# Pair-product tower: quad-field packing with 32-row half blocks, a six-slot field ring, two-group reduction and half-adds on the Pool engine

A Trainium2 kernel in raw Bass, reviewed for correctness before it was run.

## The reference

~~~python
import numpy as np
import jax
import jax.numpy as jnp
def _softmax(x, axis=-1):
    return jax.nn.softmax(x, axis=axis)
def _gelu(x):
    return jax.nn.gelu(x, approximate=True)
def _silu(x):
    return jax.nn.silu(x)
def _sigmoid(x):
    return jax.nn.sigmoid(x)
def _layernorm(x, axis=-1, eps=1e-05):
    m = jnp.mean(x, axis=axis, keepdims=True)
    v = jnp.var(x, axis=axis, keepdims=True)
    return (x - m) / jnp.sqrt(v + eps)
def _scatter_add(tgt, idx, src, axis=0):
    return tgt.at[idx].add(src)
def _segment_sum(src, seg, n):
    return jax.ops.segment_sum(src, seg, n)
kernel_name = 'mk_dlrm_tower_d1_rec_r8_87b1d5'
def setup_inputs(seed: int=0):
    np.random.seed(seed)
    _w = jnp.asarray
    def _rec_inputs():
        import jax
        import jax.numpy as jnp
        _tk = jax.random.key(seed)
        dense_ctx = jax.random.normal(jax.random.fold_in(_tk, 190), (512, 16), jnp.float32)
        ids = jnp.stack([jax.random.randint(jax.random.fold_in(_tk, 200 + f), (512,), 0, v, jnp.int32) for f, v in enumerate([12500, 1250, 1000, 1000, 1250, 1000, 1000, 12500, 1000, 125000, 1250, 1250, 1000, 1250, 1250, 125000, 12500, 12500, 125000, 12500, 1000, 1250, 1250, 1000, 1250, 1000, 12500, 1250, 1000, 12500, 1250, 1000, 1250, 1250, 1000, 1000, 1000, 1250, 1250, 1250])], axis=1)
        tbl_0 = 0.05 * jax.random.normal(jax.random.fold_in(_tk, 500 + 0), (12500, 64), jnp.float32)
        tbl_1 = 0.05 * jax.random.normal(jax.random.fold_in(_tk, 500 + 1), (1250, 64), jnp.float32)
        tbl_2 = 0.05 * jax.random.normal(jax.random.fold_in(_tk, 500 + 2), (1000, 64), jnp.float32)
        tbl_3 = 0.05 * jax.random.normal(jax.random.fold_in(_tk, 500 + 3), (1000, 64), jnp.float32)
        tbl_4 = 0.05 * jax.random.normal(jax.random.fold_in(_tk, 500 + 4), (1250, 64), jnp.float32)
        tbl_5 = 0.05 * jax.random.normal(jax.random.fold_in(_tk, 500 + 5), (1000, 64), jnp.float32)
        tbl_6 = 0.05 * jax.random.normal(jax.random.fold_in(_tk, 500 + 6), (1000, 64), jnp.float32)
        tbl_7 = 0.05 * jax.random.normal(jax.random.fold_in(_tk, 500 + 7), (12500, 64), jnp.float32)
        tbl_8 = 0.05 * jax.random.normal(jax.random.fold_in(_tk, 500 + 8), (1000, 64), jnp.float32)
        tbl_9 = 0.05 * jax.random.normal(jax.random.fold_in(_tk, 500 + 9), (125000, 64), jnp.float32)
        tbl_10 = 0.05 * jax.random.normal(jax.random.fold_in(_tk, 500 + 10), (1250, 64), jnp.float32)
        tbl_11 = 0.05 * jax.random.normal(jax.random.fold_in(_tk, 500 + 11), (1250, 64), jnp.float32)
        tbl_12 = 0.05 * jax.random.normal(jax.random.fold_in(_tk, 500 + 12), (1000, 64), jnp.float32)
        tbl_13 = 0.05 * jax.random.normal(jax.random.fold_in(_tk, 500 + 13), (1250, 64), jnp.float32)
        tbl_14 = 0.05 * jax.random.normal(jax.random.fold_in(_tk, 500 + 14), (1250, 64), jnp.float32)
        tbl_15 = 0.05 * jax.random.normal(jax.random.fold_in(_tk, 500 + 15), (125000, 64), jnp.float32)
        tbl_16 = 0.05 * jax.random.normal(jax.random.fold_in(_tk, 500 + 16), (12500, 64), jnp.float32)
        tbl_17 = 0.05 * jax.random.normal(jax.random.fold_in(_tk, 500 + 17), (12500, 64), jnp.float32)
        tbl_18 = 0.05 * jax.random.normal(jax.random.fold_in(_tk, 500 + 18), (125000, 64), jnp.float32)
        tbl_19 = 0.05 * jax.random.normal(jax.random.fold_in(_tk, 500 + 19), (12500, 64), jnp.float32)
        tbl_20 = 0.05 * jax.random.normal(jax.random.fold_in(_tk, 500 + 20), (1000, 64), jnp.float32)
        tbl_21 = 0.05 * jax.random.normal(jax.random.fold_in(_tk, 500 + 21), (1250, 64), jnp.float32)
        tbl_22 = 0.05 * jax.random.normal(jax.random.fold_in(_tk, 500 + 22), (1250, 64), jnp.float32)
        tbl_23 = 0.05 * jax.random.normal(jax.random.fold_in(_tk, 500 + 23), (1000, 64), jnp.float32)
        tbl_24 = 0.05 * jax.random.normal(jax.random.fold_in(_tk, 500 + 24), (1250, 64), jnp.float32)
        tbl_25 = 0.05 * jax.random.normal(jax.random.fold_in(_tk, 500 + 25), (1000, 64), jnp.float32)
        tbl_26 = 0.05 * jax.random.normal(jax.random.fold_in(_tk, 500 + 26), (12500, 64), jnp.float32)
        tbl_27 = 0.05 * jax.random.normal(jax.random.fold_in(_tk, 500 + 27), (1250, 64), jnp.float32)
        tbl_28 = 0.05 * jax.random.normal(jax.random.fold_in(_tk, 500 + 28), (1000, 64), jnp.float32)
        tbl_29 = 0.05 * jax.random.normal(jax.random.fold_in(_tk, 500 + 29), (12500, 64), jnp.float32)
        tbl_30 = 0.05 * jax.random.normal(jax.random.fold_in(_tk, 500 + 30), (1250, 64), jnp.float32)
        tbl_31 = 0.05 * jax.random.normal(jax.random.fold_in(_tk, 500 + 31), (1000, 64), jnp.float32)
        tbl_32 = 0.05 * jax.random.normal(jax.random.fold_in(_tk, 500 + 32), (1250, 64), jnp.float32)
        tbl_33 = 0.05 * jax.random.normal(jax.random.fold_in(_tk, 500 + 33), (1250, 64), jnp.float32)
        tbl_34 = 0.05 * jax.random.normal(jax.random.fold_in(_tk, 500 + 34), (1000, 64), jnp.float32)
        tbl_35 = 0.05 * jax.random.normal(jax.random.fold_in(_tk, 500 + 35), (1000, 64), jnp.float32)
        tbl_36 = 0.05 * jax.random.normal(jax.random.fold_in(_tk, 500 + 36), (1000, 64), jnp.float32)
        tbl_37 = 0.05 * jax.random.normal(jax.random.fold_in(_tk, 500 + 37), (1250, 64), jnp.float32)
        tbl_38 = 0.05 * jax.random.normal(jax.random.fold_in(_tk, 500 + 38), (1250, 64), jnp.float32)
        tbl_39 = 0.05 * jax.random.normal(jax.random.fold_in(_tk, 500 + 39), (1250, 64), jnp.float32)
        _rk = jax.random.fold_in(_tk, 7)
        W_top1 = 0.0354441 * jax.random.normal(jax.random.fold_in(_tk, 801), (796, 512), jnp.float32)
        W_top2 = 0.0441942 * jax.random.normal(jax.random.fold_in(_tk, 802), (512, 256), jnp.float32)
        W_top3 = 0.0625 * jax.random.normal(jax.random.fold_in(_tk, 803), (256, 1), jnp.float32)
        b_top1 = jnp.zeros((512,), jnp.float32)
        b_top2 = jnp.zeros((256,), jnp.float32)
        return (dense_ctx, ids, tbl_0, tbl_1, tbl_2, tbl_3, tbl_4, tbl_5, tbl_6, tbl_7, tbl_8, tbl_9, tbl_10, tbl_11, tbl_12, tbl_13, tbl_14, tbl_15, tbl_16, tbl_17, tbl_18, tbl_19, tbl_20, tbl_21, tbl_22, tbl_23, tbl_24, tbl_25, tbl_26, tbl_27, tbl_28, tbl_29, tbl_30, tbl_31, tbl_32, tbl_33, tbl_34, tbl_35, tbl_36, tbl_37, tbl_38, tbl_39, W_top1, b_top1, W_top2, b_top2, W_top3)
    dense_ctx, ids, tbl_0, tbl_1, tbl_2, tbl_3, tbl_4, tbl_5, tbl_6, tbl_7, tbl_8, tbl_9, tbl_10, tbl_11, tbl_12, tbl_13, tbl_14, tbl_15, tbl_16, tbl_17, tbl_18, tbl_19, tbl_20, tbl_21, tbl_22, tbl_23, tbl_24, tbl_25, tbl_26, tbl_27, tbl_28, tbl_29, tbl_30, tbl_31, tbl_32, tbl_33, tbl_34, tbl_35, tbl_36, tbl_37, tbl_38, tbl_39, W_top1, b_top1, W_top2, b_top2, W_top3 = _rec_inputs()
    def _L0_rec_setup():
        import jax, jax.numpy as jnp
        import numpy as np
        def _pair_indices(num_fields):
            i_idx, j_idx = np.triu_indices(num_fields, k=1)
            return (jnp.asarray(i_idx), jnp.asarray(j_idx))
        key = jax.random.key(seed)
        k1, k2 = jax.random.split(key)
        B, F, D = (256, 40, 64)
        P = F * (F - 1) // 2
        x = jax.random.normal(k1, (B, F, D), dtype=jnp.float32)
        W = jax.random.normal(k2, (P, D, D), dtype=jnp.float32) * (1.0 / np.sqrt(D))
        return {'x': x, 'W': W}
    _L0_rec_all = _L0_rec_setup()
    _L0_rec_in = {k: v for k, v in _L0_rec_all.items() if k in ('W',)}
    del _L0_rec_all
    return {'dense_ctx': dense_ctx, 'ids': ids, 'tbl_0': tbl_0, 'tbl_1': tbl_1, 'tbl_2': tbl_2, 'tbl_3': tbl_3, 'tbl_4': tbl_4, 'tbl_5': tbl_5, 'tbl_6': tbl_6, 'tbl_7': tbl_7, 'tbl_8': tbl_8, 'tbl_9': tbl_9, 'tbl_10': tbl_10, 'tbl_11': tbl_11, 'tbl_12': tbl_12, 'tbl_13': tbl_13, 'tbl_14': tbl_14, 'tbl_15': tbl_15, 'tbl_16': tbl_16, 'tbl_17': tbl_17, 'tbl_18': tbl_18, 'tbl_19': tbl_19, 'tbl_20': tbl_20, 'tbl_21': tbl_21, 'tbl_22': tbl_22, 'tbl_23': tbl_23, 'tbl_24': tbl_24, 'tbl_25': tbl_25, 'tbl_26': tbl_26, 'tbl_27': tbl_27, 'tbl_28': tbl_28, 'tbl_29': tbl_29, 'tbl_30': tbl_30, 'tbl_31': tbl_31, 'tbl_32': tbl_32, 'tbl_33': tbl_33, 'tbl_34': tbl_34, 'tbl_35': tbl_35, 'tbl_36': tbl_36, 'tbl_37': tbl_37, 'tbl_38': tbl_38, 'tbl_39': tbl_39, 'W_top1': W_top1, 'b_top1': b_top1, 'W_top2': W_top2, 'b_top2': b_top2, 'W_top3': W_top3, 'L0_rec_W': _L0_rec_in['W']}
def reference(dense_ctx, ids, tbl_0, tbl_1, tbl_2, tbl_3, tbl_4, tbl_5, tbl_6, tbl_7, tbl_8, tbl_9, tbl_10, tbl_11, tbl_12, tbl_13, tbl_14, tbl_15, tbl_16, tbl_17, tbl_18, tbl_19, tbl_20, tbl_21, tbl_22, tbl_23, tbl_24, tbl_25, tbl_26, tbl_27, tbl_28, tbl_29, tbl_30, tbl_31, tbl_32, tbl_33, tbl_34, tbl_35, tbl_36, tbl_37, tbl_38, tbl_39, W_top1, b_top1, W_top2, b_top2, W_top3, L0_rec_W):
    import jax
    import jax.numpy as jnp
    def _L0_rec_ref(x, W):
        import jax, jax.numpy as jnp
        import numpy as np
        def _pair_indices(num_fields):
            i_idx, j_idx = np.triu_indices(num_fields, k=1)
            return (jnp.asarray(i_idx), jnp.asarray(j_idx))
        B, F, D = x.shape
        i_idx, j_idx = _pair_indices(F)
        vi = x[:, i_idx, :]
        vj = x[:, j_idx, :]
        viW = jnp.einsum('bpd,pde->bpe', vi, W)
        out = jnp.einsum('bpe,bpe->bp', viW, vj)
        return out
    e = jnp.stack([tbl_0[ids[:, 0]], tbl_1[ids[:, 1]], tbl_2[ids[:, 2]], tbl_3[ids[:, 3]], tbl_4[ids[:, 4]], tbl_5[ids[:, 5]], tbl_6[ids[:, 6]], tbl_7[ids[:, 7]], tbl_8[ids[:, 8]], tbl_9[ids[:, 9]], tbl_10[ids[:, 10]], tbl_11[ids[:, 11]], tbl_12[ids[:, 12]], tbl_13[ids[:, 13]], tbl_14[ids[:, 14]], tbl_15[ids[:, 15]], tbl_16[ids[:, 16]], tbl_17[ids[:, 17]], tbl_18[ids[:, 18]], tbl_19[ids[:, 19]], tbl_20[ids[:, 20]], tbl_21[ids[:, 21]], tbl_22[ids[:, 22]], tbl_23[ids[:, 23]], tbl_24[ids[:, 24]], tbl_25[ids[:, 25]], tbl_26[ids[:, 26]], tbl_27[ids[:, 27]], tbl_28[ids[:, 28]], tbl_29[ids[:, 29]], tbl_30[ids[:, 30]], tbl_31[ids[:, 31]], tbl_32[ids[:, 32]], tbl_33[ids[:, 33]], tbl_34[ids[:, 34]], tbl_35[ids[:, 35]], tbl_36[ids[:, 36]], tbl_37[ids[:, 37]], tbl_38[ids[:, 38]], tbl_39[ids[:, 39]]], axis=1)
    z = _L0_rec_ref(e, L0_rec_W)
    z = z.reshape(z.shape[0], -1)
    h = jnp.concatenate([z, dense_ctx], axis=1)
    h = jnp.maximum(h @ W_top1 + b_top1, 0.0)
    h = jnp.maximum(h @ W_top2 + b_top2, 0.0)
    y = h @ W_top3
    return y
_drawn_inputs = setup_inputs
def setup_inputs(seed=0):
    import zlib
    import numpy as np
    out = dict(_drawn_inputs(seed))
    spreads = {'b_top1': (0.0, 0.1), 'b_top2': (0.0, 0.1)}
    factors = {'tbl_0': 2.694}
    for name, (base, spread) in spreads.items():
        noise = np.random.default_rng([zlib.crc32(name.encode()), seed]).standard_normal(out[name].shape)
        drawn = base * np.exp(spread * noise) if base else spread * noise
        out[name] = jnp.asarray(drawn.astype(out[name].dtype))
    for name, factor in factors.items():
        out[name] = (out[name] * factor).astype(out[name].dtype)
    return out
~~~

## The kernel before

This version passed the check below.

~~~python
from contextlib import ExitStack
import numpy as np
import concourse.bass as bass
from concourse import mybir
F32 = mybir.dt.float32
I32 = mybir.dt.int32
ALU = mybir.AluOpType
ACT = mybir.ActivationFunctionType
P = 128
BATCH = 512
BT = BATCH // P
FIELDS = 40
DIM = 64
DENSE = 16
PAIRS = FIELDS * (FIELDS - 1) // 2
KP = FIELDS // 2
SP_ = KP // 2
H1, H2 = 512, 256
BLOCKS = 4
PER_CHUNK = 16
FETCHED_AT = (0, 16)
LOOKED_UP = 2
CODE_RING = 7
G_RING = 4
W_RING = 12
P_RING = 4
STEPS = 3
def pair(i, j):
    return i * FIELDS - i * (i + 1) // 2 + j - i - 1
def plan_groups():
    groups = []
    for k in reversed(range(KP)):
        for M in range(k // 2 + 1, SP_):
            groups.append((k, [(i, (pair(i, 2 * m), pair(i, 2 * m + 1)), m)
                               for m in (2 * M, 2 * M + 1) for i in (2 * k, 2 * k + 1)]))
        if k % 2 == 0:
            own = [(2 * k, (None, pair(2 * k, 2 * k + 1)), k),
                   (2 * k + 3, (pair(2 * k + 2, 2 * k + 3), None), k + 1)]
            cross = [(i, (pair(i, 2 * k + 2), pair(i, 2 * k + 3)), k + 1) for i in (2 * k, 2 * k + 1)]
            groups.append((k, own + cross))
    groups.insert(3, groups.pop(0))
    return groups
GROUPS = plan_groups()
NG = len(GROUPS)
NU = NG // 2
CHUNKS = -(-NG // PER_CHUNK)
LAST_ROWS = 2 * (NG - PER_CHUNK * (CHUNKS - 1))
DENSE_AT = 32 * (BLOCKS - 1) + LAST_ROWS
AHEAD = 1
PARAMS_AT = 12
def arrival(k):
    return KP - 1 - k
def first_group(u):
    return next((n for n, (k, _) in enumerate(GROUPS) if arrival(k) >= u), NG)
SPLIT_FIRST = (0, 2, 3, 1)
FIRST = len(SPLIT_FIRST)
def place(u):
    return SPLIT_FIRST.index(u) if u < FIRST else u
def order():
    u = 0
    for n in range(NG):
        while u < KP and first_group(u) - AHEAD <= n:
            yield "fields", u
            u += 1
        yield "group", n
def table_split(rows):
    used = max(d for d in range(1, P + 1) if rows % d == 0)
    return used, rows // used
def tower_kernel(nc, w_units, ids, ids_by_field, tables, dense, w1, b1, w2, b2, w3, out):
    with ExitStack() as ctx:
        def sb(name, shape, dt=F32):
            return ctx.enter_context(nc.sbuf_tensor(name, shape, dt))
        def ps(name, shape, dt=F32):
            return ctx.enter_context(nc.psum_tensor(name, shape, dt))
        def sem(name):
            return ctx.enter_context(nc.semaphore(name))
        ids_sb = sb("ids_sb", [P, FIELDS * BT], I32)
        ident = sb("ident", [P, P])
        looked_up = [2 * (KP - 1 - u) + f for u in range(LOOKED_UP) for f in range(2)]
        splits = {f: table_split(tables[f].shape[0]) for f in looked_up}
        first_row = sb("first_row", [P, len(looked_up)], I32)
        first_row_f = sb("first_row_f", [P, len(looked_up)])
        halves = sb("halves", [P, 2 * (2 * PER_CHUNK - 1)])
        rows = sb("rows", [P, G_RING, BT, 2 * DIM])
        E = sb("E", [P, KP, BATCH])
        w_sb = sb("w_sb", [P, W_RING, BLOCKS * P])
        prod = sb("prod", [P, P_RING, BLOCKS, BATCH])
        scratch = prod[:].rearrange("p a b n -> p (a b n)")
        small, at = {}, 0
        for f in looked_up:
            used, c = splits[f]
            small[f] = scratch[0:used, at:at + c * DIM].rearrange("p (c n) -> p c n", c=c)
            at += c * DIM
        ids_wide = scratch[:, at:at + len(looked_up) * BATCH].bitcast(I32).rearrange(
            "p (f n) -> p f n", f=len(looked_up))
        at += len(looked_up) * BATCH
        codes = scratch[:, at:at + CODE_RING * BATCH].rearrange(
            "p (c n) -> p c n", c=CODE_RING)
        z = sb("z", [P, CHUNKS, BATCH])
        w1_sb = sb("w1_sb", [P, CHUNKS, H1])
        w2_sb = sb("w2_sb", [P, H1 // P, H2])
        w3_sb = sb("w3_sb", [P, H2 // P])
        b1_sb = sb("b1_sb", [P, H1 // P])
        b2_sb = sb("b2_sb", [P, H2 // P])
        y_sb = sb("y_sb", [1, BATCH])
        h1 = E[:, 0:H1 // P, :]
        h2 = E[:, H1 // P:H1 // P + H2 // P, :]
        ps_t = ps("ps_t", [P, STEPS, 2, BATCH])
        ps_e = ps("ps_e", [P, BATCH])
        ps_z = ps("ps_z", [P, BATCH])
        free = [(2 * NG + s) % STEPS for s in range(STEPS)]
        h1_bank = [ps_e[:], ps_t[:, free[0], 0, :], ps_t[:, free[0], 1, :], ps_t[:, free[1], 0, :]]
        h2_bank = [ps_t[:, free[1], 1, :], ps_t[:, free[2], 0, :]]
        y_bank = ps_t[:, free[2], 1, :]
        e_bank = [ps_e[:], ps_t[:, STEPS - 1, 0, :], ps_t[:, STEPS - 1, 1, :]] + [ps_e[:]] * (KP - 3)
        ids_loaded = sem("ids_loaded")
        params_loaded = sem("params_loaded")
        wide_loaded = [sem(f"wide_loaded{u}") for u in range(LOOKED_UP)]
        small_loaded = {f: sem(f"small_loaded{f}") for f in looked_up}
        first_row_ready = sem("first_row_ready")
        first_row_cast = sem("first_row_cast")
        code_ready = sem("code_ready")
        code_used = sem("code_used")
        ident_zeroed = sem("ident_zeroed")
        ident_ready = sem("ident_ready")
        halves_zeroed = sem("halves_zeroed")
        halves_ready = sem("halves_ready")
        rows_loaded = [sem(f"rows_loaded{i}") for i in range(G_RING)]
        transposed = sem("transposed")
        e_copied = sem("e_copied")
        w_loaded = [sem(f"w_loaded{i}") for i in range(W_RING)]
        step_done = sem("step_done")
        product_ready = sem("product_ready")
        group_reduced = sem("group_reduced")
        z_copied = sem("z_copied")
        z_tail_copied = sem("z_tail_copied")
        h1_summed = sem("h1_summed")
        h1_ready = sem("h1_ready")
        h2_summed = sem("h2_summed")
        h2_ready = sem("h2_ready")
        y_summed = sem("y_summed")
        y_ready = sem("y_ready")
        stored = sem("stored")
        code_list = [[(f, c) for c in range(max(splits[f][1] for f in looked_up[2 * u:2 * u + 2]))
                      for f in looked_up[2 * u:2 * u + 2] if c < splits[f][1]] for u in range(LOOKED_UP)]
        def wait_rows(eng, u):
            g = u - LOOKED_UP
            eng.wait_ge(rows_loaded[g % G_RING], 16 * 2 * BT * (g // G_RING + 1))
        block = ctx.enter_context(nc.Block())
        @block.sync
        def _(sp):
            sp.dma_start(ids_sb[:], ids).then_inc(ids_loaded, 16)
            for u in range(LOOKED_UP):
                sp.dma_start(ids_wide[:, 2 * u:2 * u + 2, :], ids_by_field[None, looked_up[2 * u]:looked_up[2 * u] + 2, :].
                             to_broadcast([P, 2, BATCH])).then_inc(wide_loaded[u], 16)
                for f in looked_up[2 * u:2 * u + 2]:
                    sp.dma_start(small[f], tables[f].rearrange("(p c) n -> p c n", p=splits[f][0])).then_inc(
                        small_loaded[f], 16)
            def load_params():
                for c in range(CHUNKS):
                    sp.dma_start(w1_sb[:, c, :], w1[c]).then_inc(params_loaded, 16)
                sp.dma_start(z[DENSE_AT:DENSE_AT + DENSE, CHUNKS - 1, :], dense).then_inc(params_loaded, 16)
                sp.dma_start(w2_sb[:], w2).then_inc(params_loaded, 16)
                sp.dma_start(w3_sb[:], w3).then_inc(params_loaded, 16)
                sp.dma_start(b1_sb[:], b1).then_inc(params_loaded, 16)
                sp.dma_start(b2_sb[:], b2).then_inc(params_loaded, 16)
            def load_weights(m):
                if m >= W_RING:
                    sp.wait_ge(step_done, 4 * (m - W_RING) + 4)
                sp.dma_start(w_sb[:, m % W_RING, :], w_units[m]).then_inc(w_loaded[m % W_RING], 16)
            for m in range(W_RING):
                load_weights(m)
            for kind, at in order():
                if kind == "fields":
                    if at == PARAMS_AT:
                        load_params()
                elif at % 2 == 1 and at // 2 + W_RING < NU:
                    load_weights(at // 2 + W_RING)
            sp.wait_ge(y_ready, 1)
            sp.dma_start(out, y_sb[:]).then_inc(stored, 16)
            sp.wait_ge(stored, 16)
        @block.gpsimd
        def _(pool):
            pool.memset(ident[:], 0.0).then_inc(ident_zeroed, 1)
            pool.wait_ge(ident_zeroed, 1)
            pool.affine_select(out=ident[:], in_=ident[:], compare_op=ALU.not_equal, fill=1.0, base=0,
                               pattern=[[-1, P]], channel_multiplier=1).then_inc(ident_ready, 1)
            for i, f in enumerate(looked_up):
                pool.iota(first_row[:, i:i + 1], pattern=[[0, 1]], base=0,
                          channel_multiplier=splits[f][1]).then_inc(first_row_ready, 1)
            pool.wait_ge(ids_loaded, 16)
            def gather(u):
                k = KP - 1 - u
                g = u - LOOKED_UP
                if g >= G_RING:
                    pool.wait_ge(transposed, g - G_RING + 1)
                for f in range(2):
                    for b in range(BT):
                        col = (2 * k + f) * BT + b
                        pool.indirect_dma_start(
                            rows[:, g % G_RING, b, f * DIM:(f + 1) * DIM], None, tables[2 * k + f],
                            bass.IndirectOffsetOnAxis(ap=ids_sb[:, col:col + 1], axis=0),
                        ).then_inc(rows_loaded[g % G_RING], 16)
            for u in range(LOOKED_UP, KP):
                gather(u)
        @block.scalar
        def _(act):
            def copy_fields(u):
                if u < LOOKED_UP:
                    act.wait_ge(code_used, sum(len(codes_of) for codes_of in code_list[:u + 1]))
                else:
                    act.wait_ge(transposed, u - LOOKED_UP + 1)
                act.activation(E[:, KP - 1 - u, :], e_bank[u], ACT.Copy).then_inc(e_copied, 1)
            def copy_z(c):
                if c < CHUNKS - 1:
                    act.wait_ge(group_reduced, PER_CHUNK * (c + 1))
                    act.activation(z[:, c, :], ps_z[:], ACT.Copy).then_inc(z_copied, 1)
                else:
                    act.wait_ge(group_reduced, NG)
                    top = 32 * (BLOCKS - 1)
                    act.activation(z[0:top, c, :], ps_z[0:top, :], ACT.Copy).then_inc(z_copied, 1)
            for u in SPLIT_FIRST:
                copy_fields(u)
            for kind, at in order():
                if kind == "fields":
                    if at >= FIRST:
                        copy_fields(at)
                elif at % 2 == 1 and (at - 1) % PER_CHUNK == 0 and at > 1:
                    copy_z(at // PER_CHUNK - 1)
            copy_z(CHUNKS - 1)
            act.wait_ge(params_loaded, 16 * (CHUNKS + 5))
            for m in range(H1 // P):
                act.wait_ge(h1_summed, m + 1)
                act.activation(h1[:, m, :], h1_bank[m], ACT.Relu, bias=b1_sb[:, m:m + 1]).then_inc(h1_ready, 1)
            for m in range(H2 // P):
                act.wait_ge(h2_summed, m + 1)
                act.activation(h2[:, m, :], h2_bank[m], ACT.Relu, bias=b2_sb[:, m:m + 1]).then_inc(h2_ready, 1)
            act.wait_ge(y_summed, 1)
            act.activation(y_sb[:], y_bank[0:1, :], ACT.Copy).then_inc(y_ready, 1)
        @block.vector
        def _(dve):
            dve.memset(halves[:], 0.0).then_inc(halves_zeroed, 1)
            mid = 2 * (PER_CHUNK - 1)
            dve.wait_ge(halves_zeroed, 1)
            dve.memset(halves[0:DIM, mid:mid + 1], 1.0).then_inc(halves_ready, 1)
            dve.memset(halves[DIM:P, mid + 1:mid + 2], 1.0).then_inc(halves_ready, 1)
            dve.wait_ge(first_row_ready, len(looked_up))
            dve.tensor_copy(first_row_f[:], first_row[:]).then_inc(first_row_cast, 1)
            dve.wait_ge(first_row_cast, 1)
            def encode(u):
                before = sum(len(codes_of) for codes_of in code_list[:u])
                dve.wait_ge(wide_loaded[u], 16)
                for j, (f, c) in enumerate(code_list[u], start=before):
                    if j >= CODE_RING:
                        dve.wait_ge(code_used, j - CODE_RING + 1)
                    used, i = splits[f][0], looked_up.index(f)
                    dve.tensor_scalar(codes[0:used, j % CODE_RING, :], ids_wide[0:used, i, :], float(c),
                                      first_row_f[0:used, i:i + 1], ALU.subtract, ALU.is_equal).then_inc(
                                          code_ready, 1)
            def multiply(n):
                slot = n % P_RING
                if n >= P_RING:
                    dve.wait_ge(group_reduced, n - P_RING + 1)
                blocks = GROUPS[n][1]
                for s in range(2):
                    m0, m1 = blocks[2 * s][2], blocks[2 * s + 1][2]
                    dve.wait_ge(e_copied, max(place(arrival(m)) for m in (m0, m1)) + 1)
                    dve.wait_ge(step_done, 2 * n + s + 1)
                    if m0 == m1:
                        multiplier = E[:, m0, None, :].to_broadcast([P, 2, BATCH])
                    else:
                        multiplier = E[:, m0:m0 + 2, :]
                    dve.tensor_tensor(prod[:, slot, 2 * s:2 * s + 2, :], ps_t[:, (2 * n + s) % STEPS, :, :], multiplier,
                                      ALU.mult).then_inc(product_ready, 1)
            for u in range(LOOKED_UP):
                encode(u)
            for n in range(NG):
                multiply(n)
            dve.wait_ge(group_reduced, NG)
            top = 32 * (BLOCKS - 1)
            dve.tensor_copy(z[top:top + LAST_ROWS, CHUNKS - 1, :],
                            ps_z[top:top + LAST_ROWS, :]).then_inc(z_tail_copied, 1)
        @block.tensor
        def _(pe):
            def look_up_fields(u):
                before = sum(len(codes_of) for codes_of in code_list[:u])
                for j, (f, c) in enumerate(code_list[u], start=before):
                    if u == 1 and j - before in FETCHED_AT:
                        transpose_fields(LOOKED_UP + FETCHED_AT.index(j - before))
                    if c == 0:
                        pe.wait_ge(small_loaded[f], 16)
                    pe.wait_ge(code_ready, j + 1)
                    half = f % 2 * DIM
                    last = pe.matmul(e_bank[u][half:half + DIM, :], small[f][:, c, :],
                                     codes[0:splits[f][0], j % CODE_RING, :],
                                     start=(c == 0), stop=(c == splits[f][1] - 1)).then_inc(code_used, 1)
            def transpose_fields(u):
                wait_rows(pe, u)
                if u >= 3:
                    pe.wait_ge(e_copied, u if u > 3 else 1)
                for b in range(BT):
                    last = pe.transpose(e_bank[u][:, b * P:(b + 1) * P], rows[:, (u - LOOKED_UP) % G_RING, b, :],
                                        ident[:])
                last.then_inc(transposed, 1)
            def products(n):
                m = n // 2
                if n % 2 == 0:
                    pe.wait_ge(w_loaded[m % W_RING], 16 * (m // W_RING + 1))
                k, blocks = GROUPS[n]
                pe.wait_ge(e_copied, max(place(arrival(i // 2)) for i, _, _ in blocks) + 1)
                for s in range(2):
                    step = 2 * n + s
                    if step == STEPS - 1:
                        pe.wait_ge(e_copied, FIRST)
                    if step >= STEPS:
                        pe.wait_ge(product_ready, step - STEPS + 1)
                    for j in range(2):
                        i = blocks[2 * s + j][0]
                        at, col = i % 2 * DIM, (n % 2 * 2 + s) * P
                        last = pe.matmul(ps_t[:, step % STEPS, j, :], w_sb[at:at + DIM, m % W_RING, col:col + P],
                                         E[at:at + DIM, i // 2, :], start=True, stop=True)
                    last.then_inc(step_done, 1)
            def reduce(n):
                pe.wait_ge(product_ready, 2 * n + 2)
                c, q = divmod(n, PER_CHUNK)
                if c >= 1 and q == 0:
                    pe.wait_ge(z_copied, c)
                at = 2 * (PER_CHUNK - 1 - q)
                for b in range(BLOCKS):
                    last = pe.matmul(ps_z[32 * b:32 * b + 32, :], halves[:, at:at + 32],
                                     prod[:, n % P_RING, b, :], start=(q == 0),
                                     stop=(q == PER_CHUNK - 1 or n == NG - 1))
                last.then_inc(group_reduced, 1)
            pe.wait_ge(ident_ready, 1)
            pe.wait_ge(halves_ready, 2)
            for u in range(LOOKED_UP):
                look_up_fields(u)
            for kind, at in order():
                if kind == "fields":
                    if at >= FIRST:
                        transpose_fields(at)
                else:
                    products(at)
                    if at > 1 and at % 2 == 1:
                        reduce(at - 3)
                        reduce(at - 2)
            pe.wait_ge(params_loaded, 16 * (CHUNKS + 5))
            pe.wait_ge(z_copied, CHUNKS - 1)
            pe.wait_ge(e_copied, KP)
            def sum_h1(m, c0, c1):
                for c in range(c0, c1):
                    used = DENSE_AT + DENSE if c == CHUNKS - 1 else P
                    last = pe.matmul(h1_bank[m], w1_sb[0:used, c, m * P:(m + 1) * P], z[0:used, c, :],
                                     start=(c == 0), stop=(c == CHUNKS - 1))
                return last
            sum_h1(0, 0, CHUNKS - 1)
            reduce(NG - 2)
            for m in range(1, 3):
                sum_h1(m, 0, CHUNKS - 1)
            reduce(NG - 1)
            for m in range(3, H1 // P):
                sum_h1(m, 0, CHUNKS - 1)
            pe.wait_ge(z_copied, CHUNKS)
            pe.wait_ge(z_tail_copied, 1)
            for m in range(H1 // P):
                sum_h1(m, CHUNKS - 1, CHUNKS).then_inc(h1_summed, 1)
            for c in range(H1 // P):
                pe.wait_ge(h1_ready, c + 1)
                for m in range(H2 // P):
                    last = pe.matmul(h2_bank[m], w2_sb[:, c, m * P:(m + 1) * P], h1[:, c, :],
                                     start=(c == 0), stop=(c == H1 // P - 1))
                    if c == H1 // P - 1:
                        last.then_inc(h2_summed, 1)
            for c in range(H2 // P):
                pe.wait_ge(h2_ready, c + 1)
                last = pe.matmul(y_bank[0:1, :], w3_sb[:, c:c + 1], h2[:, c, :],
                                 start=(c == 0), stop=(c == H2 // P - 1))
            last.then_inc(y_summed, 1)
def z_rows():
    at = np.full((CHUNKS, P), -1)
    for n, (_, blocks) in enumerate(GROUPS):
        for b, (_, halves, _) in enumerate(blocks):
            for h, p in enumerate(halves):
                if p is not None:
                    at[n // PER_CHUNK, 32 * b + 2 * (n % PER_CHUNK) + h] = p
    at[CHUNKS - 1, DENSE_AT:DENSE_AT + DENSE] = PAIRS + np.arange(DENSE)
    return at
def kernel(**inputs):
    from concourse import bacc
    from concourse.bass_utils import run_bass_kernel_spmd
    a = {k: np.asarray(v) for k, v in inputs.items()}
    f32 = a["L0_rec_W"].dtype
    w = np.concatenate([a["L0_rec_W"], np.zeros((1, DIM, DIM), f32)])
    rows = [[[PAIRS if p is None else p for p in halves] for _, halves, _ in blocks] for _, blocks in GROUPS]
    w_blocks = w[np.array(rows)]
    for n, (k, _) in enumerate(GROUPS):
        if rows[n][1][1] == PAIRS:
            w_blocks[n, 1, 0] = w_blocks[n, 1, 0].T
    w_units = w_blocks.reshape(NU, 2, 2, 2, 2, DIM, DIM).transpose(0, 3, 5, 1, 2, 4, 6)
    w1 = np.concatenate([a["W_top1"], np.zeros((1, H1), f32)])[z_rows()]
    arrays = {
        "w_units": w_units.reshape(NU, P, BLOCKS * P),
        "ids_t": a["ids"].reshape(BT, P, FIELDS).transpose(1, 2, 0).reshape(P, FIELDS * BT),
        "ids_by_field": a["ids"].T,
        "dense_t": a["dense_ctx"].T,
        "w1": w1,
        "b1": a["b_top1"].reshape(H1 // P, P).T,
        "w2": a["W_top2"].reshape(H1 // P, P, H2).transpose(1, 0, 2),
        "b2": a["b_top2"].reshape(H2 // P, P).T,
        "w3": a["W_top3"].reshape(H2 // P, P).T,
    }
    for f in range(FIELDS):
        arrays[f"tbl_{f}"] = a[f"tbl_{f}"]
    arrays = {f"in_{k}": np.ascontiguousarray(v) for k, v in arrays.items()}
    nc = bacc.Bacc("TRN2", target_bir_lowering=False, num_devices=1)
    ap = {k: nc.dram_tensor(k, v.shape, mybir.dt.from_np(v.dtype), kind="ExternalInput").ap()
          for k, v in arrays.items()}
    out = nc.dram_tensor("out_y", (1, BATCH), F32, kind="ExternalOutput").ap()
    tower_kernel(nc, ap["in_w_units"], ap["in_ids_t"], ap["in_ids_by_field"], [ap[f"in_tbl_{f}"] for f in range(FIELDS)],
                 ap["in_dense_t"], ap["in_w1"], ap["in_b1"], ap["in_w2"], ap["in_b2"], ap["in_w3"], out)
    r = run_bass_kernel_spmd(nc, [arrays], core_ids=[0])
    return r.results[0]["out_y"].reshape(BATCH, 1)
~~~

## The change

The rewrite packs four partner fields into one 128-partition block, each contributing half of its 64 dimensions. A group then needs one broadcast multiplier per step, taken from a rearranged copy `E4` that the Activation queue fills by DMA. The reduction handles two groups at once with sliding one-hot matrices `halves` and `quads`. For the groups in `ADDED`, the Pool engine adds the two half-products first, so the tensor engine needs fewer reduction matmuls. The full field buffer becomes a ring of six slots, and the product ring doubles to eight with the reduction trailing by `LAG`.

~~~diff
--- before.py
+++ after.py
@@ -10,53 +10,60 @@
 BATCH = 512
 BT = BATCH // P
 FIELDS = 40
 DIM = 64
+HALF = DIM // 2
 DENSE = 16
 PAIRS = FIELDS * (FIELDS - 1) // 2
 KP = FIELDS // 2
-SP_ = KP // 2
+QUADS = FIELDS // 4
 H1, H2 = 512, 256
 BLOCKS = 4
 PER_CHUNK = 16
 FETCHED_AT = (0, 16)
 LOOKED_UP = 2
 CODE_RING = 7
 G_RING = 4
+E_RING = 6
 W_RING = 12
-P_RING = 4
+P_RING = 8
 STEPS = 3
+LAG = 7
+AHEAD = 1
+GATHER_LEAD = 12
+PARAMS_AT = 12
 def pair(i, j):
     return i * FIELDS - i * (i + 1) // 2 + j - i - 1
 def plan_groups():
     groups = []
     for k in reversed(range(KP)):
-        for M in range(k // 2 + 1, SP_):
-            groups.append((k, [(i, (pair(i, 2 * m), pair(i, 2 * m + 1)), m)
-                               for m in (2 * M, 2 * M + 1) for i in (2 * k, 2 * k + 1)]))
+        groups += [(k, M) for M in range(k // 2 + 1, QUADS)]
         if k % 2 == 0:
-            own = [(2 * k, (None, pair(2 * k, 2 * k + 1)), k),
-                   (2 * k + 3, (pair(2 * k + 2, 2 * k + 3), None), k + 1)]
-            cross = [(i, (pair(i, 2 * k + 2), pair(i, 2 * k + 3)), k + 1) for i in (2 * k, 2 * k + 1)]
-            groups.append((k, own + cross))
-    groups.insert(3, groups.pop(0))
-    return groups
+            groups.append((k, None))
+    first = [(KP - 4, None), (KP - 2, None)]
+    return first + [g for g in groups if g not in first]
 GROUPS = plan_groups()
 NG = len(GROUPS)
 NU = NG // 2
 CHUNKS = -(-NG // PER_CHUNK)
 LAST_ROWS = 2 * (NG - PER_CHUNK * (CHUNKS - 1))
 DENSE_AT = 32 * (BLOCKS - 1) + LAST_ROWS
-AHEAD = 1
-PARAMS_AT = 12
+ADDED = [n for n, (_, M) in enumerate(GROUPS) if M is not None and n >= 20 and n // 2 % 2 == 1]
 def arrival(k):
     return KP - 1 - k
+def pairs_of(n):
+    k, M = GROUPS[n]
+    return [[k, k], [k, k]] if M is not None else [[k + 1, k], [k, k]]
 def first_group(u):
     return next((n for n, (k, _) in enumerate(GROUPS) if arrival(k) >= u), NG)
+def last_group(u):
+    return max(n for n in range(NG) for ks in pairs_of(n) for k in ks if arrival(k) == u)
 SPLIT_FIRST = (0, 2, 3, 1)
 FIRST = len(SPLIT_FIRST)
 def place(u):
     return SPLIT_FIRST.index(u) if u < FIRST else u
+def slot_of(k):
+    return arrival(k) % E_RING
 def order():
     u = 0
     for n in range(NG):
         while u < KP and first_group(u) - AHEAD <= n:
@@ -79,14 +86,16 @@
         looked_up = [2 * (KP - 1 - u) + f for u in range(LOOKED_UP) for f in range(2)]
         splits = {f: table_split(tables[f].shape[0]) for f in looked_up}
         first_row = sb("first_row", [P, len(looked_up)], I32)
         first_row_f = sb("first_row_f", [P, len(looked_up)])
-        halves = sb("halves", [P, 2 * (2 * PER_CHUNK - 1)])
+        halves = sb("halves", [P, 62])
+        quads = sb("quads", [P, 60])
         rows = sb("rows", [P, G_RING, BT, 2 * DIM])
-        E = sb("E", [P, KP, BATCH])
+        E = sb("E", [P, E_RING, BATCH])
+        E4 = sb("E4", [P, QUADS, 2, BATCH])
         w_sb = sb("w_sb", [P, W_RING, BLOCKS * P])
-        prod = sb("prod", [P, P_RING, BLOCKS, BATCH])
-        scratch = prod[:].rearrange("p a b n -> p (a b n)")
+        prod = sb("prod", [P, P_RING, 2, 2, BATCH])
+        scratch = prod[:].rearrange("p a s b n -> p (a s b n)")
         small, at = {}, 0
         for f in looked_up:
             used, c = splits[f]
             small[f] = scratch[0:used, at:at + c * DIM].rearrange("p (c n) -> p c n", c=c)
@@ -122,17 +131,19 @@
         code_ready = sem("code_ready")
         code_used = sem("code_used")
         ident_zeroed = sem("ident_zeroed")
         ident_ready = sem("ident_ready")
-        halves_zeroed = sem("halves_zeroed")
-        halves_ready = sem("halves_ready")
+        sums_zeroed = sem("sums_zeroed")
+        sums_ready = sem("sums_ready")
         rows_loaded = [sem(f"rows_loaded{i}") for i in range(G_RING)]
         transposed = sem("transposed")
         e_copied = sem("e_copied")
+        e4_placed = [sem(f"e4_placed{u}") for u in range(KP)]
         w_loaded = [sem(f"w_loaded{i}") for i in range(W_RING)]
         step_done = sem("step_done")
         product_ready = sem("product_ready")
-        group_reduced = sem("group_reduced")
+        halves_added = sem("halves_added")
+        two_reduced = sem("two_reduced")
         z_copied = sem("z_copied")
         z_tail_copied = sem("z_tail_copied")
         h1_summed = sem("h1_summed")
         h1_ready = sem("h1_ready")
@@ -200,35 +211,54 @@
                         pool.indirect_dma_start(
                             rows[:, g % G_RING, b, f * DIM:(f + 1) * DIM], None, tables[2 * k + f],
                             bass.IndirectOffsetOnAxis(ap=ids_sb[:, col:col + 1], axis=0),
                         ).then_inc(rows_loaded[g % G_RING], 16)
-            for u in range(LOOKED_UP, KP):
-                gather(u)
+            def add_halves(n):
+                pool.wait_ge(product_ready, 2 * n + 2)
+                pool.tensor_tensor(prod[:, n % P_RING, 0, :, :], prod[:, n % P_RING, 0, :, :],
+                                   prod[:, n % P_RING, 1, :, :], ALU.add).then_inc(halves_added, 1)
+            u = LOOKED_UP
+            for n in range(NG):
+                while u < KP and first_group(u) <= n + GATHER_LEAD:
+                    gather(u)
+                    u += 1
+                if n in ADDED:
+                    add_halves(n)
         @block.scalar
         def _(act):
             def copy_fields(u):
+                k = KP - 1 - u
                 if u < LOOKED_UP:
                     act.wait_ge(code_used, sum(len(codes_of) for codes_of in code_list[:u + 1]))
                 else:
                     act.wait_ge(transposed, u - LOOKED_UP + 1)
-                act.activation(E[:, KP - 1 - u, :], e_bank[u], ACT.Copy).then_inc(e_copied, 1)
+                if u >= E_RING:
+                    act.wait_ge(product_ready, 2 * last_group(u - E_RING) + 2)
+                    act.wait_ge(e4_placed[u - E_RING], 64)
+                act.activation(E[:, slot_of(k), :], e_bank[u], ACT.Copy).then_inc(e_copied, 1)
+                if k < 2:
+                    return
+                act.wait_ge(e_copied, place(u) + 1)
+                for f in range(2):
+                    for h in range(2):
+                        to, of = (2 * (k % 2) + f) * HALF, f * DIM + h * HALF
+                        act.dma_start(E4[to:to + HALF, k // 2, h, :], E[of:of + HALF, slot_of(k), :]).then_inc(
+                            e4_placed[u], 16)
             def copy_z(c):
-                if c < CHUNKS - 1:
-                    act.wait_ge(group_reduced, PER_CHUNK * (c + 1))
-                    act.activation(z[:, c, :], ps_z[:], ACT.Copy).then_inc(z_copied, 1)
-                else:
-                    act.wait_ge(group_reduced, NG)
-                    top = 32 * (BLOCKS - 1)
-                    act.activation(z[0:top, c, :], ps_z[0:top, :], ACT.Copy).then_inc(z_copied, 1)
+                act.wait_ge(two_reduced, PER_CHUNK // 2 * (c + 1))
+                act.activation(z[:, c, :], ps_z[:], ACT.Copy).then_inc(z_copied, 1)
             for u in SPLIT_FIRST:
                 copy_fields(u)
             for kind, at in order():
                 if kind == "fields":
                     if at >= FIRST:
                         copy_fields(at)
-                elif at % 2 == 1 and (at - 1) % PER_CHUNK == 0 and at > 1:
-                    copy_z(at // PER_CHUNK - 1)
-            copy_z(CHUNKS - 1)
+                elif at % 2 == 1 and at > LAG and (at - LAG + 2) % PER_CHUNK == 0:
+                    copy_z((at - LAG) // PER_CHUNK)
+            copy_z(CHUNKS - 2)
+            act.wait_ge(two_reduced, NU)
+            top = 32 * (BLOCKS - 1)
+            act.activation(z[0:top, CHUNKS - 1, :], ps_z[0:top, :], ACT.Copy).then_inc(z_copied, 1)
             act.wait_ge(params_loaded, 16 * (CHUNKS + 5))
             for m in range(H1 // P):
                 act.wait_ge(h1_summed, m + 1)
                 act.activation(h1[:, m, :], h1_bank[m], ACT.Relu, bias=b1_sb[:, m:m + 1]).then_inc(h1_ready, 1)
@@ -238,13 +268,15 @@
             act.wait_ge(y_summed, 1)
             act.activation(y_sb[:], y_bank[0:1, :], ACT.Copy).then_inc(y_ready, 1)
         @block.vector
         def _(dve):
-            dve.memset(halves[:], 0.0).then_inc(halves_zeroed, 1)
-            mid = 2 * (PER_CHUNK - 1)
-            dve.wait_ge(halves_zeroed, 1)
-            dve.memset(halves[0:DIM, mid:mid + 1], 1.0).then_inc(halves_ready, 1)
-            dve.memset(halves[DIM:P, mid + 1:mid + 2], 1.0).then_inc(halves_ready, 1)
+            dve.memset(halves[:], 0.0).then_inc(sums_zeroed, 1)
+            dve.memset(quads[:], 0.0).then_inc(sums_zeroed, 1)
+            dve.wait_ge(sums_zeroed, 2)
+            for h in range(2):
+                dve.memset(halves[h * DIM:(h + 1) * DIM, 30 + h:31 + h], 1.0).then_inc(sums_ready, 1)
+            for t in range(4):
+                dve.memset(quads[t * HALF:(t + 1) * HALF, 28 + t:29 + t], 1.0).then_inc(sums_ready, 1)
             dve.wait_ge(first_row_ready, len(looked_up))
             dve.tensor_copy(first_row_f[:], first_row[:]).then_inc(first_row_cast, 1)
             dve.wait_ge(first_row_cast, 1)
             def encode(u):
@@ -257,27 +289,31 @@
                     dve.tensor_scalar(codes[0:used, j % CODE_RING, :], ids_wide[0:used, i, :], float(c),
                                       first_row_f[0:used, i:i + 1], ALU.subtract, ALU.is_equal).then_inc(
                                           code_ready, 1)
             def multiply(n):
-                slot = n % P_RING
+                k, M = GROUPS[n]
                 if n >= P_RING:
-                    dve.wait_ge(group_reduced, n - P_RING + 1)
-                blocks = GROUPS[n][1]
+                    dve.wait_ge(two_reduced, (n - P_RING) // 2 + 1)
+                if M is None:
+                    dve.wait_ge(e_copied, max(place(arrival(k)), place(arrival(k + 1))) + 1)
+                elif k == 2 * M - 1:
+                    for m in (2 * M, 2 * M + 1):
+                        dve.wait_ge(e4_placed[arrival(m)], 64)
                 for s in range(2):
-                    m0, m1 = blocks[2 * s][2], blocks[2 * s + 1][2]
-                    dve.wait_ge(e_copied, max(place(arrival(m)) for m in (m0, m1)) + 1)
+                    if M is not None:
+                        multiplier = E4[:, M, s, None, :].to_broadcast([P, 2, BATCH])
+                    elif s == 0:
+                        multiplier = E[:, slot_of(k + 1):slot_of(k + 1) + 2, :]
+                    else:
+                        multiplier = E[:, slot_of(k + 1), None, :].to_broadcast([P, 2, BATCH])
                     dve.wait_ge(step_done, 2 * n + s + 1)
-                    if m0 == m1:
-                        multiplier = E[:, m0, None, :].to_broadcast([P, 2, BATCH])
-                    else:
-                        multiplier = E[:, m0:m0 + 2, :]
-                    dve.tensor_tensor(prod[:, slot, 2 * s:2 * s + 2, :], ps_t[:, (2 * n + s) % STEPS, :, :], multiplier,
+                    dve.tensor_tensor(prod[:, n % P_RING, s, :, :], ps_t[:, (2 * n + s) % STEPS, :, :], multiplier,
                                       ALU.mult).then_inc(product_ready, 1)
             for u in range(LOOKED_UP):
                 encode(u)
             for n in range(NG):
                 multiply(n)
-            dve.wait_ge(group_reduced, NG)
+            dve.wait_ge(two_reduced, NU)
             top = 32 * (BLOCKS - 1)
             dve.tensor_copy(z[top:top + LAST_ROWS, CHUNKS - 1, :],
                             ps_z[top:top + LAST_ROWS, :]).then_inc(z_tail_copied, 1)
         @block.tensor
@@ -290,11 +326,11 @@
                     if c == 0:
                         pe.wait_ge(small_loaded[f], 16)
                     pe.wait_ge(code_ready, j + 1)
                     half = f % 2 * DIM
-                    last = pe.matmul(e_bank[u][half:half + DIM, :], small[f][:, c, :],
-                                     codes[0:splits[f][0], j % CODE_RING, :],
-                                     start=(c == 0), stop=(c == splits[f][1] - 1)).then_inc(code_used, 1)
+                    pe.matmul(e_bank[u][half:half + DIM, :], small[f][:, c, :],
+                              codes[0:splits[f][0], j % CODE_RING, :],
+                              start=(c == 0), stop=(c == splits[f][1] - 1)).then_inc(code_used, 1)
             def transpose_fields(u):
                 wait_rows(pe, u)
                 if u >= 3:
                     pe.wait_ge(e_copied, u if u > 3 else 1)
@@ -305,61 +341,72 @@
             def products(n):
                 m = n // 2
                 if n % 2 == 0:
                     pe.wait_ge(w_loaded[m % W_RING], 16 * (m // W_RING + 1))
-                k, blocks = GROUPS[n]
-                pe.wait_ge(e_copied, max(place(arrival(i // 2)) for i, _, _ in blocks) + 1)
+                pe.wait_ge(e_copied, max(place(arrival(k)) for ks in pairs_of(n) for k in ks) + 1)
                 for s in range(2):
                     step = 2 * n + s
                     if step == STEPS - 1:
                         pe.wait_ge(e_copied, FIRST)
                     if step >= STEPS:
                         pe.wait_ge(product_ready, step - STEPS + 1)
                     for j in range(2):
-                        i = blocks[2 * s + j][0]
-                        at, col = i % 2 * DIM, (n % 2 * 2 + s) * P
+                        at, col = j * DIM, (n % 2 * 2 + s) * P
                         last = pe.matmul(ps_t[:, step % STEPS, j, :], w_sb[at:at + DIM, m % W_RING, col:col + P],
-                                         E[at:at + DIM, i // 2, :], start=True, stop=True)
+                                         E[at:at + DIM, slot_of(pairs_of(n)[s][j]), :], start=True, stop=True)
                     last.then_inc(step_done, 1)
-            def reduce(n):
-                pe.wait_ge(product_ready, 2 * n + 2)
-                c, q = divmod(n, PER_CHUNK)
+            def reduce_two(n):
+                c, q = divmod(n // 2, PER_CHUNK // 2)
                 if c >= 1 and q == 0:
                     pe.wait_ge(z_copied, c)
-                at = 2 * (PER_CHUNK - 1 - q)
-                for b in range(BLOCKS):
-                    last = pe.matmul(ps_z[32 * b:32 * b + 32, :], halves[:, at:at + 32],
-                                     prod[:, n % P_RING, b, :], start=(q == 0),
-                                     stop=(q == PER_CHUNK - 1 or n == NG - 1))
-                last.then_inc(group_reduced, 1)
+                for g in (n, n + 1):
+                    pe.wait_ge(product_ready, 2 * g + 2)
+                    if g in ADDED:
+                        pe.wait_ge(halves_added, ADDED.index(g) + 1)
+                for s in range(2):
+                    for g in (n, n + 1):
+                        if s == 1 and g in ADDED:
+                            continue
+                        if GROUPS[g][1] is None:
+                            ones = halves[:, 30 - 4 * q - 2 * s:62 - 4 * q - 2 * s]
+                        else:
+                            ones = quads[:, 28 - 4 * q:60 - 4 * q]
+                        for j in range(2):
+                            to = 32 * (2 * (g % 2) + j)
+                            last = pe.matmul(ps_z[to:to + 32, :], ones, prod[:, g % P_RING, s, j, :],
+                                             start=(q == 0 and s == 0),
+                                             stop=((q == PER_CHUNK // 2 - 1 or n == NG - 2)
+                                                   and (s == 1 or g in ADDED)))
+                last.then_inc(two_reduced, 1)
             pe.wait_ge(ident_ready, 1)
-            pe.wait_ge(halves_ready, 2)
+            pe.wait_ge(sums_ready, 6)
             for u in range(LOOKED_UP):
                 look_up_fields(u)
             for kind, at in order():
                 if kind == "fields":
                     if at >= FIRST:
                         transpose_fields(at)
                 else:
                     products(at)
-                    if at > 1 and at % 2 == 1:
-                        reduce(at - 3)
-                        reduce(at - 2)
-            pe.wait_ge(params_loaded, 16 * (CHUNKS + 5))
-            pe.wait_ge(z_copied, CHUNKS - 1)
-            pe.wait_ge(e_copied, KP)
+                    if at >= LAG and at % 2 == 1:
+                        reduce_two(at - LAG)
             def sum_h1(m, c0, c1):
                 for c in range(c0, c1):
                     used = DENSE_AT + DENSE if c == CHUNKS - 1 else P
                     last = pe.matmul(h1_bank[m], w1_sb[0:used, c, m * P:(m + 1) * P], z[0:used, c, :],
                                      start=(c == 0), stop=(c == CHUNKS - 1))
                 return last
-            sum_h1(0, 0, CHUNKS - 1)
-            reduce(NG - 2)
-            for m in range(1, 3):
-                sum_h1(m, 0, CHUNKS - 1)
-            reduce(NG - 1)
-            for m in range(3, H1 // P):
+            reduce_two(NG - 6)
+            pe.wait_ge(params_loaded, 16 * (CHUNKS + 5))
+            pe.wait_ge(z_copied, CHUNKS - 2)
+            pe.wait_ge(e_copied, KP)
+            sum_h1(0, 0, CHUNKS - 2)
+            reduce_two(NG - 4)
+            sum_h1(0, CHUNKS - 2, CHUNKS - 1)
+            pe.wait_ge(product_ready, 2 * NG - 2)
+            sum_h1(1, 0, CHUNKS - 1)
+            reduce_two(NG - 2)
+            for m in range(2, H1 // P):
                 sum_h1(m, 0, CHUNKS - 1)
             pe.wait_ge(z_copied, CHUNKS)
             pe.wait_ge(z_tail_copied, 1)
             for m in range(H1 // P):
@@ -377,27 +424,42 @@
                                  start=(c == 0), stop=(c == H2 // P - 1))
             last.then_inc(y_summed, 1)
 def z_rows():
     at = np.full((CHUNKS, P), -1)
-    for n, (_, blocks) in enumerate(GROUPS):
-        for b, (_, halves, _) in enumerate(blocks):
-            for h, p in enumerate(halves):
-                if p is not None:
-                    at[n // PER_CHUNK, 32 * b + 2 * (n % PER_CHUNK) + h] = p
+    for n, (k, M) in enumerate(GROUPS):
+        for j in range(2):
+            row = at[n // PER_CHUNK, 32 * (2 * (n % 2) + j) + 4 * (n // 2 % (PER_CHUNK // 2)):][:4]
+            if M is not None:
+                row[:] = [pair(2 * k + j, 4 * M + t) for t in range(4)]
+            else:
+                row[1 - j] = pair(2 * k + 2, 2 * k + 3) if j == 0 else pair(2 * k, 2 * k + 1)
+                row[2:] = [pair(2 * k + j, 2 * k + 2), pair(2 * k + j, 2 * k + 3)]
     at[CHUNKS - 1, DENSE_AT:DENSE_AT + DENSE] = PAIRS + np.arange(DENSE)
+    return at
+def weight_index():
+    d, e = np.arange(DIM)[:, None], np.arange(DIM)[None, :]
+    at = np.full((NG, 2, 2, DIM, P), PAIRS * DIM * DIM)
+    for n, (k, M) in enumerate(GROUPS):
+        for j in range(2):
+            if M is not None:
+                for s in range(2):
+                    for t in range(4):
+                        at[n, s, j, :, t * HALF:(t + 1) * HALF] = (
+                            pair(2 * k + j, 4 * M + t) * DIM * DIM + d * DIM + (e + s * HALF))[:, :HALF]
+            else:
+                for t in range(2):
+                    at[n, 1, j, :, t * DIM:(t + 1) * DIM] = pair(2 * k + j, 2 * k + 2 + t) * DIM * DIM + d * DIM + e
+        if M is None:
+            at[n, 0, 0, :, DIM:] = pair(2 * k + 2, 2 * k + 3) * DIM * DIM + d * DIM + e
+            at[n, 0, 1, :, :DIM] = pair(2 * k, 2 * k + 1) * DIM * DIM + e * DIM + d
     return at
 def kernel(**inputs):
     from concourse import bacc
     from concourse.bass_utils import run_bass_kernel_spmd
     a = {k: np.asarray(v) for k, v in inputs.items()}
     f32 = a["L0_rec_W"].dtype
-    w = np.concatenate([a["L0_rec_W"], np.zeros((1, DIM, DIM), f32)])
-    rows = [[[PAIRS if p is None else p for p in halves] for _, halves, _ in blocks] for _, blocks in GROUPS]
-    w_blocks = w[np.array(rows)]
-    for n, (k, _) in enumerate(GROUPS):
-        if rows[n][1][1] == PAIRS:
-            w_blocks[n, 1, 0] = w_blocks[n, 1, 0].T
-    w_units = w_blocks.reshape(NU, 2, 2, 2, 2, DIM, DIM).transpose(0, 3, 5, 1, 2, 4, 6)
+    w = np.concatenate([a["L0_rec_W"].reshape(-1), np.zeros(1, f32)])
+    w_units = w[weight_index()].reshape(NU, 2, 2, 2, DIM, P).transpose(0, 3, 4, 1, 2, 5)
     w1 = np.concatenate([a["W_top1"], np.zeros((1, H1), f32)])[z_rows()]
     arrays = {
         "w_units": w_units.reshape(NU, P, BLOCKS * P),
         "ids_t": a["ids"].reshape(BT, P, FIELDS).transpose(1, 2, 0).reshape(P, FIELDS * BT),
~~~

## The check

The check is the build for the chip, then a run in the instruction-level simulator with its race detector on. The run must end, and the outputs must be finite and agree with the reference within bounds. The ways it can end:

A. it passes
B. a data race: two accesses to the same memory (SBUF, PSUM or DRAM) that nothing orders, a PSUM bank conflict among them
C. a semaphore race: a wait that different increments can meet, or an increment or clear that is not ordered with a wait and can change what the wait sees
D. deadlock or hang: instructions wait on each other for ever, whether the build finds the cycle, the simulator stops, or the run times out
E. NaN or inf turns up in an output or on the way
F. wrong values: finite, but they differ from the reference by more than the check allows
G. a read of memory that was never written or still holds another tile's data, or an access out of bounds
H. the build refuses the kernel: no space, an operand or instruction that the hardware rules do not allow, or a check of the builder such as low-precision accumulation
I. the chip stops the program with an error

## The review, before the run

**Sizes.** `plan_groups` gives 90 quad groups and 10 `None` groups: NG=100, NU=50, CHUNKS=7, LAST_ROWS=8, DENSE_AT=104. SBUF comes to about 188,000 bytes per partition, under the roughly 208 KiB that the Trainium skill's "SBUF — State Buffer" page gives as usable. PSUM stays at 6+1+1 banks. Scratch uses 8064 elements of a 16384-element `prod`.

**E ring, the largest new hazard.** `copy_fields(u)` for u≥6 overwrites the slot of u-6.
- It waits on `product_ready` at `2 * last_group(u - E_RING) + 2` and on `e4_placed[u - E_RING]` at 64.
- `last_group` goes through `pairs_of`, which names both k+1 and k for `None` groups, so matmul and multiplier reads are both covered. PE reads reach ACT through `step_done` and then `product_ready`.
- The waits are satisfiable: u=6 needs groups 0–1 and is copied before group 8; u=10 needs group 8, before group 24; u=18 needs group 48, before group 80.
- The slice `slot_of(k + 1):slot_of(k + 1) + 2` never wraps: k is even, so the first slot is 0, 2 or 4.

**E4.** Each field pair with k of at least 2 sends four DMAs on its own semaphore, waited at the full 64. ACT first waits on its own `e_copied`. DVE waits only when `k == 2 * M - 1`, which is always the first group using that M: (17,9) at 2, (15,8) at 4, down to (1,1) at 81. `E4[:, 0]` is never written or read.

**prod ring.** `multiply(n)` waits for `two_reduced` at `(n - P_RING) // 2 + 1`, exactly the unit holding group n-8.
- For odd `at`, `products(at)` needs `multiply(at-1)` begun, hence unit (at-9)/2. PE issued that unit's reduction at at-2, so there is no cycle.
- Pool's in-place add follows both products of its group. PE waits `ADDED.index(g) + 1` before reading, and DVE reuses the slot only after `two_reduced`.

**Pool order.** `gather(u)` waits for field u-4 to be transposed, and sits before the add for group `first_group(u) - 12`. To reach that transpose PE needs adds only up to about `first_group(u-4) - 8`. Four consecutive first groups span at least 12 (4 to 16), so those adds precede the gather.

**ps_z.** PE reduces units in order: 0–92 in the loop, then 94, 96 and 98.
- `copy_z` fires at 21, 37, 53, 69 and 85 for chunks 0–4, matching `reduce_two(14)`, 30, 46, 62 and 78. Chunk 5 follows the loop and depends only on `reduce_two(94)`.
- The `q == 0` wait protects each restart.
- Each (g%2, j) owns one 32-partition quadrant, with one `start` and one correct `stop`, also where `s == 1` is skipped. This fits the zero-region rule on the skill's "PSUM — Partial Sum Buffer" page.

**Tail.** 200%3=2, so `free` is [2,0,1]. Slot 2's last step is 197, and `wait_ge(product_ready, 2 * NG - 2)` covers it before `sum_h1(1)`. Slots 0 and 1 are used after `reduce_two(98)`, which waits for 200. `h1` and `h2` occupy E slots 0–5. The last E4 DMAs were waited on by DVE, and that ordering reaches ACT through `z_tail_copied` and `h1_summed`.

**Layouts.**
- Quad output row t*32+e' holds column e'+32s of W for field 4M+t, matching `to = (2 * (k % 2) + f) * HALF` and `of = f * DIM + h * HALF`.
- In `None` groups, block j=0 leaves its result in the upper half (row 1). Block j=1 uses the transposed W in the lower half (row 0). `z_rows` agrees on both.
- Window starts `30 - 4q - 2s` and `28 - 4q` reach exactly 0 at q=7.
- The weight transpose yields (j, d) partitions and (g, s, column), matching `col`.
- The zero weights and -1 rows select appended zeros.

**Also safe.** `sums_ready` totals 2+4=6, `params_loaded` totals 12 DMAs of 16 each, and both one-hot tensors are fully zeroed first. Pool touches only SBUF. Each DVE multiply has one PSUM input.

The place deserving least trust is the E ring together with its DMA readers, because its ordering is transitive across four engines. Every link traced above has a wait.

Chances: A 89%, B 4%, C 1%, D 2%, E 0.5%, F 2%, G 0.5%, H 1%, I 0%.
Forecast: A

## The result

The version passed the check. It also gave the right result on a Trainium2 chip.

## Why

The pass matches the orderings that the code spells out. No run with a part left out is shown, so every "would break" below is worked out from the code and not run.

**E ring.** Field u reuses the slot of field u-6. In `copy_fields`, ACT waits on `product_ready` at `2 * last_group(u - E_RING) + 2` and on `e4_placed[u - E_RING]` at 64.
- The first wait covers the DVE multiplier reads. It also covers the PE reads, because DVE waits on `step_done` before each product.
- The second wait covers the four DMAs that read the slot.
- `last_group` goes through `pairs_of`, which lists k+1 for a `None` group. Field pair 15 (u=4) is last used by group 8, `(14, None)`. Counting only the first member of each `GROUPS` entry would give group 5. That wait alone would then not cover group 8's reads. The wait on `transposed` would still order them, because PE transposes field 10 only after `products(23)`, which waits for 45 products (not run).

**E4.** Each field pair with k of at least 2 has its own semaphore, filled by four DMAs of 16 and waited on only at 64. DVE waits at `k == 2 * M - 1`, which is the first group to use that M. DVE runs in order, so later groups with the same M need no further wait.

**Product ring and lag.** `multiply(n)` waits for the unit holding group n-8. `products(9)` needs the 17th `product_ready`, which is the first half of `multiply(8)`. That multiply needs `two_reduced` at 1, and PE issues `reduce_two(0)` at item 7, before `products(9)`. With `LAG` at 9, `reduce_two(0)` would come after `products(9)` in PE order. PE would then wait for DVE while DVE waited for a reduction behind PE's own wait (not run).

**Pool order.** Pool now both gathers and adds, in one queue.
- The loop puts `gather(u)` where `first_group(u) <= n + GATHER_LEAD`, so the adds run between gathers.
- Suppose the earlier plain loop of gathers had stayed in front of all the adds. PE would stop in item 29, where `reduce_two(22)` waits for `halves_added` at 1. Field 11 would be the last one transposed.
- Pool would stop at `gather(16)`, which needs field 12 transposed, with the first add still behind it. That is a deadlock (not run).

**Half-adds.** `add_halves` waits for both products of its group and writes in place. PE waits for `ADDED.index(g) + 1` and skips `s == 1` for those groups. Unit 49 mixes the two kinds: group 98 is added and group 99 is not. The `stop` term `(s == 1 or g in ADDED)` closes both, and `last` falls on group 99's final matmul.

**Row layout.** Each of a quad group's two blocks j fills rows 4q to 4q+3 of its own 32-partition quadrant. `None` groups fill the same four rows in two steps, by shifting the `halves` window two columns. `z_rows` names the same rows, and rows without a pair select the appended zero row of W_top1.

**Tail.** `h1` and `h2` take exactly the six E slots. The last DMA reads of `E`, which fill `E4`, are ordered before ACT's writes through DVE's waits, `z_tail_copied` and `h1_summed`. `sum_h1(1)` writes a `ps_t` slot whose last step is 197, and `pe.wait_ge(product_ready, 2 * NG - 2)` covers that step.

The evidence does not settle which of these waits are tight in practice. A pass cannot show which could be dropped, nor whether the rewrite is faster.

## On a chip

A simulator pass leaves open how the many small E4 copies finish on real DMA engines. The Trainium skill's page "DMA: Bandwidth & Descriptors" says a transfer's pieces finish independently and only the full count means that all data landed, and the code waits for the full 64. The version did give the right result on a Trainium2 chip, but that does not show that every ordering holds under other timings.

## The review in hindsight

The forecast was right. The deciding step was tracing the E ring through `last_group` and `pairs_of`, together with the `e4_placed` wait, and then checking that the waits can be met: "u=6 needs groups 0–1 and is copied before group 8; u=10 needs group 8, before group 24".

One step is inexact. The review wrote "Four consecutive first groups span at least 12 (4 to 16)". The first gather that waits is u=6, which waits for field 2; `first_group(6)` is 9 and `first_group(2)` is 0, so the span is 9. The conclusion survives. `ADDED` starts at group 22, and the first gather placed behind any add is u=12, at n=24, where the span is 36 minus 16. Field 2 is also transposed during the lookup, before any group.

## What to carry to other kernels

When a whole buffer becomes a ring, list every reader of a slot, including DMAs and operands named only indirectly. Check that the reuse wait covers the last of them, and that this last use comes earlier in every engine's order than the point where the reuse is needed. When an engine that feeds a pipeline also takes on work from its far end, write out the two interleaved in queue order and compare the ring depth with the lag in real numbers. Give each group of in-flight DMAs its own semaphore and wait for the full count.
